# A change to a kernel

A Trainium2 kernel in raw Bass. Each change is traced through the code before it is run; then its result is given, and at the end why.

## The kernel

This version passes the check below. Lines that stand in the diff are not repeated here, as marked.

~~~python
from contextlib import ExitStack
import concourse.bass as bass
from concourse import mybir
F32 = mybir.dt.float32
F32R = mybir.dt.float32r
I32 = mybir.dt.int32
ALU = mybir.AluOpType
ACT = mybir.ActivationFunctionType
B, F, D = 512, 27, 128
DENSE, H1, H2 = 16, 512, 256
P = 128
STRIP = 32
# ... lines 13 to 38 stand in the diff
SLOTS = max(N_GATHERED)
AT_ID = [sum(N_GATHERED[:i]) for i in range(len(TILES))]
PER_BANK = BANK // P
GROUPS = [[range(g, min(g + PER_BANK, ng)) for g in range(0, ng, PER_BANK)] for ng in N_GATHERED]
TURN_BANKS = 2
K_STEPS = (F - 1) // 2
PAIRS = F * K_STEPS
BLOCKS = -(-(PAIRS + DENSE) // P)
PAIRS_IN = [min(P, PAIRS - c * P) for c in range(BLOCKS)]
K_IN = [min(P, PAIRS + DENSE - c * P) for c in range(BLOCKS)]
# ... lines 49 to 90 stand in the diff
        n = min(len(UNITS), used + MARK_BUFS)
# ... lines 92 to 98 stand in the diff
    with ctx:
        def sb(name, shape, dt=F32):
            return ctx.enter_context(nc.sbuf_tensor(name, shape, dt))
        def pb(name, shape):
            return ctx.enter_context(nc.psum_tensor(name, shape, F32))
        def sem(name):
            return ctx.enter_context(nc.semaphore(name))
        ids_sb = sb("ids_sb", [P, sum(N_GATHERED)], I32)
# ... lines 107 to 120 stand in the diff
        pairs = sb("pairs", [P, F, K_STEPS])
        pairs_flat = pairs[:, :, :].rearrange("p a k -> p (a k)")
        zT = sb("zT", [P, BLOCKS, B])
        w1_sb = sb("w1_sb", [P, BLOCKS, H1])
        w2_sb = sb("w2_sb", [P, M1, H2])
        small_sb = sb("small_sb", [P, M1 + M2 + M2])
        b1_sb, b2_sb, w3_sb = small_sb[:, 0:M1], small_sb[:, M1:M1 + M2], small_sb[:, M1 + M2:]
        h1T = sb("h1T", [P, M1, P])
        h2T = sb("h2T", [P, M2, P])
        y_sb = sb("y_sb", [1, B])
        ident = sb("ident", [P, P])
        turn_ps = pb("turn_ps", [P, TURN_BANKS, BANK])
        ids_ps = pb("ids_ps", [P, 2, BANK])
        gram_ps = pb("gram_ps", [P, STRIP, STRIP])
# ... lines 135 to 140 stand in the diff
        small_in = sem("small_in")
        dense_in = sem("dense_in")
        ident_zero = sem("ident_zero")
        ident_ready = sem("ident_ready")
        row_no_made = sem("row_no_made")
# ... lines 146 to 151 stand in the diff
        low_ready = sem("low_ready")
        spread = sem("spread")
        marked = sem("marked")
        marked_too = sem("marked_too")
        away_ready = sem("away_ready")
        marks_used = sem("marks_used")
        turned = sem("turned")
        taken = sem("taken")
        products = sem("products")
        regrouped = sem("regrouped")
        repeated = sem("repeated")
        early_ready = sem("early_ready")
        late_ready = sem("late_ready")
        paired = sem("paired")
        z_ready = sem("z_ready")
        l1_done = sem("l1_done")
        h1_ready = sem("h1_ready")
        l2_done = sem("l2_done")
        h2_ready = sem("h2_ready")
# ... lines 171 to 178 stand in the diff
            return turn_ps[:, e % (TURN_BANKS + 2 if e < FIRST_RING else TURN_BANKS), :]
        def mark_of(unit, c):
            n = JOBS[unit[0]][1]
            return marks[:, UNITS.index(unit) % MARK_BUFS, (c - unit[1]) * n:(c - unit[1] + 1) * n]
        def marks_of(unit):
            j, c0, c1 = unit
            return marks[:, UNITS.index(unit) % MARK_BUFS, 0:(c1 - c0) * JOBS[j][1]].rearrange(
                "p (c b) -> p c b", c=c1 - c0)
        def window(n, a0, a1):
            flat = gram[0:n, :, :].rearrange("p j i -> p (j i)")
            start = flat[:, (a0 + 1) * STRIP + a0:]
            return bass.AP(start.tensor, start.offset,
                           [list(start.ap[0]), [STRIP + 1, a1 - a0], [STRIP, K_STEPS]])
        block = ctx.enter_context(nc.Block())
        @block.sync
# ... lines 194 to 211 stand in the diff
        @block.gpsimd
        def _(pool):
            nc.gpsimd.memset(ident[:, :], 0.0).then_inc(ident_zero, 1)
# ... lines 215 to 222 stand in the diff
                for s in range(N_GATHERED[i]):
                    if i >= ROW_BUFS and s % PER_BANK == 0:
                        pool.wait_ge(turned, TURNS.index(("turn", i - ROW_BUFS, s // PER_BANK)) + 1)
                    nc.gpsimd.indirect_dma_start(
                        out=rows[0:n, i % ROW_BUFS, s, :], out_offset=None, in_=tables[PLACES[s]],
                        in_offset=bass.IndirectOffsetOnAxis(ap=ids_sb[0:n, AT_ID[i] + s:AT_ID[i] + s + 1], axis=0),
                    ).then_inc(row_in[i % ROW_BUFS][s], 16)
# ... lines 230 to 240 stand in the diff
                    if j >= 2:
                        pe.wait_ge(away_ready, j - 1)
                    nc.tensor.matmul(chain[:, j % 2, 0:n], pick[:, j, :], fids_r[:, b0:b0 + n],
                                     start=True, stop=True)
                if j >= 2:
                    pe.wait_ge(marked, through(BY_DVE, j - 2))
                nc.tensor.matmul(ids_ps[:, j % 2, 0:n], pick[:, j, :], fids_r[:, b0:b0 + n],
                                 start=True, stop=True).then_inc(spread, 1)
            def warm(times, bank):
                for _ in range(times):
                    nc.tensor.matmul(bank[:, 0:P], ident[:, :], ident[:, :], start=True, stop=True)
            pe.wait_ge(ident_ready, 1)
            warm(WARM_FIRST, turn_ps[:, 0, :])
            pe.wait_ge(fids_ready, 1)
            pe.wait_ge(pick_ready, 1)
            spread_ids(0)
            spread_ids(1)
            warm(WARM_SECOND, turn_ps[:, 0, :])
            pe.wait_ge(gram_cleared, 1)
# ... lines 260 to 273 stand in the diff
                        else:
                            pe.wait_ge(marked, BY_DVE.index(unit) + 1)
                        for c in range(c0, c1):
# ... lines 277 to 289 stand in the diff
                                                   rows[0:n, i % ROW_BUFS, s, :], ident[0:n, 0:n])
# ... lines 291 to 315 stand in the diff
                        last = nc.tensor.transpose(chain[0:PAIRS_IN[c], step[2], c * P:c * P + n],
                                                   pairs_flat[0:n, c * P:c * P + PAIRS_IN[c]],
                                                   ident[0:n, 0:n])
# ... lines 319 to 355 stand in the diff
                                                start=c == 0, stop=c == M2 - 1)
                    last.then_inc(l3_done, 1)
# ... lines 358 to 371 stand in the diff
                u = UNITS.index(unit)
                if c0 == 0:
# ... lines 374 to 393 stand in the diff
                        dve.wait_ge(late_ready, i)
                    nc.vector.transpose(gram[0:n, 0:F, :], gram_ps[0:n, :, 0:F].rearrange("p s j -> p j s"),
                                        ).then_inc(regrouped, 1)
                    dve.wait_ge(regrouped, i + 1)
                    if i >= 1:
                        dve.wait_ge(paired, 2 * i)
                    nc.vector.tensor_copy(pairs[0:n, 0:EARLY, :], window(n, 0, EARLY)).then_inc(early_ready, 1)
                elif kind == "pairs":
                    b0, n = TILES[i]
                    dve.wait_ge(paired, 2 * i + more[0] + 1)
                    for c in PART_BLOCKS[more[0]]:
                        last = nc.vector.tensor_copy(zT[0:PAIRS_IN[c], c, b0:b0 + n],
                                                     chain[0:PAIRS_IN[c], more[0], c * P:c * P + n])
# ... lines 407 to 449 stand in the diff
                    turns += 1
                    act.wait_ge(turned, turns)
# ... lines 452 to 458 stand in the diff
                                   gram[0:n, 0:K_STEPS, K_STEPS:F]).then_inc(repeated, 1)
                    act.wait_ge(repeated, i + 1)
# ... lines 461 to 478 stand in the diff
                    nc.scalar.copy(y_sb[0:1, b0:b0 + n], chain[0:1, 0, 0:n]).then_inc(y_ready, 1)
def kernel(**inputs):
    import concourse.bacc as bacc
    import numpy as np
    from concourse.bass_utils import run_bass_kernel_spmd
    order = []
    for a in range(F):
        for k in range(1, K_STEPS + 1):
            low, high = sorted((PLACES[a], PLACES[(a + k) % F]))
            order.append(high * (high - 1) // 2 + low)
    order += range(PAIRS, PAIRS + DENSE)
    ids = np.asarray(inputs["ids"])
    w1 = np.asarray(inputs["W_top1"])
# ... lines 492 to 498 stand in the diff
        "small": np.concatenate([x.reshape(-1, P).T for x in (b1, b2, w3)], axis=1),
        "denseT": np.ascontiguousarray(np.asarray(inputs["dense_ctx"]).T),
    }
    nc = bacc.Bacc("TRN2", target_bir_lowering=False, num_devices=1)
    at = {n: nc.dram_tensor(n, a.shape, mybir.dt.from_np(a.dtype), kind="ExternalInput").ap()
          for n, a in arrays.items()}
    out = nc.dram_tensor("y", (1, B), F32, kind="ExternalOutput").ap()
    build(nc, at["ids"], at["found_ids"], [at[f"tbl_{f}"] for f in range(F)],
          at["w1"], at["w2"], at["small"], at["denseT"], out)
    result = run_bass_kernel_spmd(nc, [arrays], core_ids=[0])
    return result.results[0]["y"].reshape(B, 1)
~~~

## The check

Each version is built for the chip and then run in the instruction-level simulator with its race detector on. The run must end, and the outputs must be finite and agree with the reference within bounds. A version can fail by a data race, a semaphore race, a deadlock, NaN or inf, wrong values, a read of memory that it has not written, or a refusal by the build. The simulator fills memory that was never written with NaN and refuses most reads of bytes that still belong to an earlier tile.

## Change 1, to the kernel above

~~~diff
--- before.py
+++ after.py
@@ -13,26 +13,35 @@
 BANK = 512
 M1, M2 = H1 // P, H2 // P
 TILES = [(b, P) for b in range(0, B, P)]
-ROWS, ROWS_EACH = 1000, 8
-TP = ROWS // ROWS_EACH
+TP = 125
 TP_EVEN = TP // 16 * 16
-FOUND = [(1, 0), (2, 0), (8, 0), (12, 0), (15, 0), (17, 128), (18, 128), (22, 128), (23, 128), (25, 256)]
-JOBS = [(s0, B - s0) for _, s0 in FOUND]
+FOUND = [(1, 0, 8), (2, 0, 8), (8, 0, 8), (12, 0, 8), (15, 0, 8), (17, 0, 8),
+         (18, 128, 8), (22, 128, 8), (23, 128, 8), (25, 128, 8), (0, 128, 10), (3, 128, 10)]
+JOBS = [(s0, B - s0) for _, s0, _ in FOUND]
+CHUNKS = [c for _, _, c in FOUND]
+MOST = max(CHUNKS)
 NEEDED = [len([1 for s0, _ in JOBS if s0 <= b0]) for b0, _ in TILES]
 MARK_SIZE = 1024
 def chunks(n):
     return 1 << (MARK_SIZE // n).bit_length() - 1
-UNITS = [(j, c, c + chunks(n)) for j, (_, n) in enumerate(JOBS) for c in range(0, ROWS_EACH, chunks(n))]
+UNITS = [(j, c, c + chunks(n)) for j, (_, n) in enumerate(JOBS) for c in range(0, CHUNKS[j], chunks(n))]
+def units_of(j):
+    return [u for u in UNITS if u[0] == j]
+HALF = [units_of(j)[(len(units_of(j)) + 1) // 2][1] for j in range(len(JOBS))]
+def chunks_in(j, h):
+    return (0, HALF[j]) if h == 0 else (HALF[j], CHUNKS[j])
+def units_in(j, h):
+    return [u for u in units_of(j) if (u[1] >= HALF[j]) == bool(h)]
 HELPED = 4
-BY_ACT = [u for u in UNITS if u[0] < HELPED and u[2] == ROWS_EACH]
+BY_ACT = [u for u in UNITS if u[0] < HELPED and u[2] == CHUNKS[u[0]]]
 BY_DVE = [u for u in UNITS if u not in BY_ACT]
 MB = 8
 MARK_BUFS, RAW_BUFS, SPLIT_BUFS, ROW_BUFS = MB, 3, 3, 2
-def units_of(j):
-    return [u for u in UNITS if u[0] == j]
 def through(units, j):
     return len([u for u in units if u[0] <= j])
-PLACES = [f for f in range(F) if f not in [x for x, _ in FOUND]] + [f for f, _ in FOUND[::-1]]
+def highs(j, h):
+    return h + 1 if j == 0 else j + 2
+PLACES = [f for f in range(F) if f not in [x for x, _, _ in FOUND]] + [f for f, _, _ in FOUND[::-1]]
 def place_of(j):
     return F - 1 - j
 N_GATHERED = [F - n for n in NEEDED]
@@ -49,42 +58,43 @@
 DENSE_AT = PAIRS_IN[-1]
 PART_BLOCKS = [[0], list(range(1, BLOCKS))]
 EARLY = P // K_STEPS + 1
-WARM_ROWS = 6
-WARM = 5
-WARM_FIRST = 4
-WARM_SECOND = 5
+WARM_FIRST = 8
+WARM_SECOND = 6
+GRAM_PARTS = 4
 def steps():
     turns = [[("turn", i, g) for g in range(len(GROUPS[i]))] for i in range(len(TILES))]
+    halves = [("find", j, h) for j in range(NEEDED[0], len(JOBS)) for h in range(2)]
+    def gram(i, between):
+        out = []
+        for q in range(GRAM_PARTS):
+            out += [("gram", i, q)] + between[q]
+        return out
+    def l1(i):
+        return [("l1", i, m) for m in range(M1)]
+    def l2(i):
+        return [("l2", i, m) for m in range(M2)]
     order = []
-    first = NEEDED[0]
-    for j in range(first):
-        order += [("find", j), turns[0].pop(0)]
-    order += turns[0][:-1] + turns[0][-1:]
-    for i in range(len(TILES)):
-        t = turns[i + 1] if i + 1 < len(TILES) else []
-        lo, hi = NEEDED[i], NEEDED[min(i + 1, len(TILES) - 1)]
-        cut = [lo + (hi - lo) * x // 3 for x in range(4)]
-        f = [[("find", j) for j in range(cut[x], cut[x + 1])] for x in range(3)]
-        l2 = [("l2", i - 1)] if 0 < i < len(TILES) - 1 else []
-        l3 = [("l3", i - 1)] if i else []
-        if i + 1 < len(TILES):
-            order += [("gram", i, 0)] + t[:1] + [("gram", i, 1)] + l2 + f[0] + t[1:2] + l3
-        else:
-            order += [("gram", i, 0)] + l3 + [("gram", i, 1)]
-        if i + 1 == len(TILES):
-            order += [("warm", WARM)]
-        order += [("pairs", i, 0)] + t[2:3] + [("pairs", i, 1)] + f[1]
-        if i + 2 < len(TILES):
-            order += t[3:4] + f[2] + t[4:] + [("l1", i)]
-        else:
-            order += [("l1", i)] + t[3:4] + [("l2", i)] + t[4:]
-    order += [("l3", i)]
+    for j in range(NEEDED[0]):
+        order += [("find", j, 0), ("find", j, 1)] + turns[0][j:j + 1]
+    order += turns[0][NEEDED[0]:]
+    h, t = halves, turns[1]
+    order += gram(0, [h[0:1], h[1:2], h[2:3], h[3:4]])
+    order += t[0:1] + [("pairs", 0, 0), ("pairs", 0, 1)] + h[4:5] + l1(0) + h[5:6] + t[1:2] + h[6:9] + t[2:3] + h[9:]
+    order += t[3:]
+    t = turns[2]
+    order += gram(1, [[("l2", 0, 0)], [("l2", 0, 1)], t[0:1], t[1:2]])
+    order += [("l3", 0)] + t[2:3] + [("pairs", 1, 0), ("pairs", 1, 1)] + t[3:]
+    t = turns[3]
+    order += gram(2, [[x] for x in l1(1)])
+    order += t[0:1] + l2(1) + [("pairs", 2, 0), ("pairs", 2, 1)] + t[1:2] + [("l3", 1)] + t[2:3] + l1(2) + t[3:]
+    order += gram(3, [[("l2", 2, 0)], [("l2", 2, 1)], [("l3", 2)], []])
+    order += [("pairs", 3, 0), ("pairs", 3, 1)] + l1(3) + l2(3) + [("l3", 3)]
     return order
 STEPS = steps()
-RING = [s for s in STEPS if s[0] in ("find", "turn")]
+RING = [s for s in STEPS if s[0] == "turn" or s[0] == "find" and s[2] == 1]
 FIRST_RING = len([s for s in STEPS[:STEPS.index(("gram", 0, 0))] if s in RING])
-LAST_FIRST_TURN = ("turn", 0, len(GROUPS[0]) - 1)
 TURNS = [s for s in STEPS if s[0] == "turn"]
+CHAIN = [(s, 0 if s[0] == "l3" else s[2] % 2) for s in STEPS if s[0] in ("pairs", "l1", "l2", "l3")]
 def marks_order():
     made, used, before = 0, 0, []
     for s in STEPS:
@@ -92,7 +102,7 @@
         before.append(UNITS[made:n])
         made = max(made, n)
         if s[0] == "find":
-            used += len(units_of(s[1]))
+            used += len(units_in(s[1], s[2]))
     return before
 def build(nc, ids, found_ids, tables, w1, w2, small, denseT, out):
     ctx = ExitStack()
@@ -107,14 +117,14 @@
         rows = sb("rows", [P, ROW_BUFS, SLOTS, D])
         rowsT = sb("rowsT", [P, B * F])
         rowsT_f = rowsT[:, :].rearrange("p (b f) -> p f b", f=F)
-        raw = sb("raw", [TP, RAW_BUFS, ROWS_EACH * D])
-        high = sb("high", [TP, SPLIT_BUFS, ROWS_EACH * D], F32R)
-        low = sb("low", [TP, SPLIT_BUFS, ROWS_EACH * D], F32R)
+        raw = sb("raw", [TP, RAW_BUFS, MOST * D])
+        high = sb("high", [TP, SPLIT_BUFS, MOST * D], F32R)
+        low = sb("low", [TP, SPLIT_BUFS, MOST * D], F32R)
         fids = sb("fids", [len(FOUND), B], I32)
-        fids_r = sb("fids_r", [len(FOUND), B], F32R)
-        pick = sb("pick", [len(FOUND), len(FOUND), P], F32R)
-        row_no_i = sb("row_no_i", [P, ROWS_EACH], I32)
-        row_no = sb("row_no", [P, ROWS_EACH])
+        fids_r = sb("fids_r", [P, B], F32R)
+        pick = sb("pick", [P, len(FOUND), P], F32R)
+        row_no_i = {c: sb(f"row_no_i{c}", [P, c], I32) for c in sorted(set(CHUNKS))}
+        row_no = {c: sb(f"row_no{c}", [P, c]) for c in sorted(set(CHUNKS))}
         away = sb("away", [TP, MARK_SIZE])
         marks = sb("marks", [TP, MARK_BUFS, MARK_SIZE], F32R)
         gram = sb("gram", [P, F + K_STEPS, STRIP])
@@ -135,6 +145,7 @@
         chain = pb("chain", [P, 2, BANK])
         ids_in = sem("ids_in")
         fids_in = sem("fids_in")
+        first_half_in = [sem(f"first_half_in{h}") for h in range(2)]
         raw_in = [sem(f"raw_in{r}") for r in range(RAW_BUFS)]
         w1_in = sem("w1_in")
         w2_in = sem("w2_in")
@@ -146,6 +157,7 @@
         row_no_ready = sem("row_no_ready")
         gram_cleared = sem("gram_cleared")
         pick_ready = sem("pick_ready")
+        fids_cleared = sem("fids_cleared")
         fids_ready = sem("fids_ready")
         row_in = [[sem(f"row_in{r}_{s}") for s in range(SLOTS)] for r in range(ROW_BUFS)]
         high_ready = sem("high_ready")
@@ -171,8 +183,10 @@
         l3_done = sem("l3_done")
         y_ready = sem("y_ready")
         out_done = sem("out_done")
+        def ring_at(step):
+            return RING.index(step[:2] + (1,) if step[0] == "find" else step)
         def ring_bank(step):
-            e = RING.index(step)
+            e = ring_at(step)
             if e < FIRST_RING and e % (TURN_BANKS + 2) >= TURN_BANKS:
                 at = (e % (TURN_BANKS + 2) - TURN_BANKS) * STRIP // 2
                 return gram_ps[:, at:at + STRIP // 2, :].rearrange("p g j -> p (g j)")
@@ -194,18 +208,30 @@
         def _(sp):
             sp.dma_start(ids_sb[:, :], ids).then_inc(ids_in, 16)
             sp.dma_start(fids[:, :], found_ids).then_inc(fids_in, 16)
-            for k, (f, _) in enumerate(FOUND):
+            for k, (f, _, c) in enumerate(FOUND):
                 if k >= RAW_BUFS:
-                    sp.wait_ge(low_ready, k - RAW_BUFS + 1)
-                whole = tables[f].rearrange("(p r) d -> p (r d)", r=ROWS_EACH)
-                for p0, p1 in ((0, TP_EVEN), (TP_EVEN, TP)):
-                    sp.dma_start(raw[p0:p1, k % RAW_BUFS, :], whole[p0:p1, :]).then_inc(raw_in[k % RAW_BUFS], 16)
+                    sp.wait_ge(low_ready, 2 * (k - RAW_BUFS + 1))
+                whole = tables[f].rearrange("(p r) d -> p (r d)", r=c)
+                if k == 0:
+                    for h in range(2):
+                        d0, d1 = (x * D for x in chunks_in(k, h))
+                        sp.dma_start(raw[TP_EVEN:TP, k, d0:d1], whole[TP_EVEN:TP, d0:d1]).then_inc(first_half_in[h], 16)
+                else:
+                    for p0, p1 in ((0, TP_EVEN), (TP_EVEN, TP)):
+                        sp.dma_start(raw[p0:p1, k % RAW_BUFS, 0:c * D],
+                                     whole[p0:p1, :]).then_inc(raw_in[k % RAW_BUFS], 16)
                 if k == 1:
                     sp.dma_start(small_sb[:, :], small).then_inc(small_in, 16)
-            sp.dma_start(zT[DENSE_AT:DENSE_AT + DENSE, BLOCKS - 1, :], denseT).then_inc(dense_in, 16)
-            for c in range(BLOCKS):
-                sp.dma_start(w1_sb[0:K_IN[c], c, :], w1[c * P:c * P + K_IN[c], :]).then_inc(w1_in, 16)
-            sp.dma_start(w2_sb[:, :, :], w2.rearrange("(m p) n -> p m n", p=P)).then_inc(w2_in, 16)
+                if k == 4:
+                    sp.dma_start(zT[DENSE_AT:DENSE_AT + DENSE, BLOCKS - 1, :], denseT).then_inc(dense_in, 16)
+                if 4 <= k < 4 + BLOCKS:
+                    c = k - 4
+                    whole_16 = K_IN[c] // 16 * 16
+                    for p0, p1 in ((0, whole_16), (whole_16, K_IN[c])):
+                        if p1 > p0:
+                            sp.dma_start(w1_sb[p0:p1, c, :], w1[c * P + p0:c * P + p1, :]).then_inc(w1_in, 16)
+                if k == 4 + BLOCKS:
+                    sp.dma_start(w2_sb[:, :, :], w2.rearrange("(m p) n -> p m n", p=P)).then_inc(w2_in, 16)
             sp.wait_ge(y_ready, len(TILES))
             sp.dma_start(out, y_sb[:, :]).then_inc(out_done, 16)
             sp.wait_ge(out_done, 16)
@@ -215,8 +241,9 @@
             pool.wait_ge(ident_zero, 1)
             nc.gpsimd.affine_select(out=ident[:, :], in_=ident[:, :], compare_op=ALU.not_equal, fill=1.0,
                                     base=0, pattern=[[-1, P]], channel_multiplier=1).then_inc(ident_ready, 1)
-            nc.gpsimd.iota(row_no_i[:, :], pattern=[[1, ROWS_EACH]], base=0,
-                           channel_multiplier=ROWS_EACH).then_inc(row_no_made, 1)
+            for c in row_no_i:
+                nc.gpsimd.iota(row_no_i[c][:, :], pattern=[[1, c]], base=0,
+                               channel_multiplier=c).then_inc(row_no_made, 1)
             for i, (_, n) in enumerate(TILES):
                 if i == 0:
                     pool.wait_ge(ids_in, 16)
@@ -230,11 +257,25 @@
         @block.tensor
         def _(pe):
             def use_ring(step):
-                e = RING.index(step)
+                e = ring_at(step)
                 banks = TURN_BANKS + 2 if e < FIRST_RING else TURN_BANKS
                 if e >= banks:
                     pe.wait_ge(taken, e - banks + 1)
                 return ring_bank(step)
+            def chain_free(step):
+                at = [s for s, _ in CHAIN].index(step)
+                before = [s for s, bank in CHAIN[:at] if bank == CHAIN[at][1]]
+                if not before:
+                    return
+                kind, i, *part = before[-1]
+                if kind == "pairs":
+                    pe.wait_ge(z_ready, 2 * i + part[0] + 1)
+                elif kind == "l1":
+                    pe.wait_ge(h1_ready, M1 * i + part[0] + 1)
+                elif kind == "l2":
+                    pe.wait_ge(h2_ready, M2 * i + part[0] + 1)
+                else:
+                    pe.wait_ge(y_ready, i + 1)
             def spread_ids(j):
                 b0, n = JOBS[j]
                 if j < HELPED:
@@ -260,14 +301,15 @@
             in_ring = 0
             for step in STEPS:
                 kind, i = step[:2]
-                in_ring += kind in ("find", "turn")
+                in_ring += step in RING
                 if kind == "find":
                     _, n = JOBS[i]
-                    bank = use_ring(step)
-                    pe.wait_ge(low_ready, i + 1)
-                    for unit in units_of(i):
+                    half = step[2]
+                    bank = use_ring(step) if half == 0 else ring_bank(step)
+                    pe.wait_ge(low_ready, 2 * i + half + 1)
+                    for unit in units_in(i, half):
                         _, c0, c1 = unit
-                        if c1 == ROWS_EACH and i + 2 < len(JOBS):
+                        if c1 == CHUNKS[i] and i + 2 < len(JOBS):
                             spread_ids(i + 2)
                         if unit in BY_ACT:
                             pe.wait_ge(marked_too, BY_ACT.index(unit) + 1)
@@ -277,13 +319,11 @@
                             for part in (high, low):
                                 last = nc.tensor.matmul(
                                     bank[:, 0:n], part[:, i % SPLIT_BUFS, c * D:(c + 1) * D], mark_of(unit, c),
-                                    start=c == 0 and part is high, stop=c == ROWS_EACH - 1 and part is low)
+                                    start=c == 0 and part is high, stop=c == CHUNKS[i] - 1 and part is low)
                         last.then_inc(marks_used, 1)
                 elif kind == "turn":
                     n = TILES[i][1]
                     bank = use_ring(step)
-                    if step == LAST_FIRST_TURN:
-                        warm(WARM_ROWS, bank)
                     for m, s in enumerate(GROUPS[i][step[2]]):
                         pe.wait_ge(row_in[i % ROW_BUFS][s], 16 * (i // ROW_BUFS + 1))
                         last = nc.tensor.transpose(bank[:, m * n:(m + 1) * n],
@@ -291,25 +331,24 @@
                     last.then_inc(turned, 1)
                 elif kind == "gram":
                     b0, n = TILES[i]
-                    half = step[2]
-                    if half == 0:
+                    part = step[2]
+                    if part == 0:
                         pe.wait_ge(taken, in_ring)
                         if i >= 1:
                             pe.wait_ge(regrouped, i)
-                    for g in range(half * STRIP // 2, (half + 1) * STRIP // 2):
+                    for g in range(part * STRIP // GRAM_PARTS, (part + 1) * STRIP // GRAM_PARTS):
                         for s in range(n // STRIP):
                             at = (b0 + s * STRIP + g) * F
                             places = rowsT[:, at:at + F]
                             last = nc.tensor.matmul(gram_ps[s * STRIP:s * STRIP + F, g, 0:F], places, places,
                                                     start=True, stop=True)
-                    if half == 1:
+                    if part == GRAM_PARTS - 1:
                         last.then_inc(products, 1)
                 elif kind == "pairs":
                     n = TILES[i][1]
+                    chain_free(step)
                     if step[2] == 0:
                         pe.wait_ge(early_ready, i + 1)
-                        if i >= 1:
-                            pe.wait_ge(y_ready, i)
                     else:
                         pe.wait_ge(late_ready, i + 1)
                     for c in PART_BLOCKS[step[2]]:
@@ -319,37 +358,35 @@
                     last.then_inc(paired, 1)
                 elif kind == "l1":
                     b0, n = TILES[i]
-                    if i == 0:
-                        pe.wait_ge(w1_in, 16 * BLOCKS)
+                    m = step[2]
+                    if i == 0 and m == 0:
+                        pe.wait_ge(w1_in, 16 * (BLOCKS + 1))
                         pe.wait_ge(dense_in, 16)
-                    for m in range(M1):
-                        if m >= 2:
-                            pe.wait_ge(h1_ready, M1 * i + m - 1)
-                        for c in range(BLOCKS):
-                            if m == 0 and c < 2:
-                                pe.wait_ge(z_ready, 2 * i + c + 1)
-                            last = nc.tensor.matmul(chain[:, m % 2, m * P:m * P + n],
-                                                    w1_sb[0:K_IN[c], c, m * P:(m + 1) * P],
-                                                    zT[0:K_IN[c], c, b0:b0 + n],
-                                                    start=c == 0, stop=c == BLOCKS - 1)
-                        last.then_inc(l1_done, 1)
+                    chain_free(step)
+                    for c in range(BLOCKS):
+                        if m == 0 and c < 2:
+                            pe.wait_ge(z_ready, 2 * i + c + 1)
+                        last = nc.tensor.matmul(chain[:, m % 2, m * P:m * P + n],
+                                                w1_sb[0:K_IN[c], c, m * P:(m + 1) * P],
+                                                zT[0:K_IN[c], c, b0:b0 + n],
+                                                start=c == 0, stop=c == BLOCKS - 1)
+                    last.then_inc(l1_done, 1)
                 elif kind == "l2":
                     n = TILES[i][1]
-                    if i == 0:
+                    m = step[2]
+                    if i == 0 and m == 0:
                         pe.wait_ge(w2_in, 16)
-                    pe.wait_ge(h1_ready, M1 * i + M1 - 1)
-                    for m in range(M2):
-                        for c in range(M1):
-                            if m == 0 and c == M1 - 1:
-                                pe.wait_ge(h1_ready, M1 * i + M1)
-                            last = nc.tensor.matmul(chain[:, m % 2, m * P:m * P + n],
-                                                    w2_sb[:, c, m * P:(m + 1) * P], h1T[:, c, 0:n],
-                                                    start=c == 0, stop=c == M1 - 1)
-                        last.then_inc(l2_done, 1)
-                elif kind == "warm":
-                    warm(i, turn_ps[:, 0, :])
+                    chain_free(step)
+                    for c in range(M1):
+                        if m == 0:
+                            pe.wait_ge(h1_ready, M1 * i + c + 1)
+                        last = nc.tensor.matmul(chain[:, m % 2, m * P:m * P + n],
+                                                w2_sb[:, c, m * P:(m + 1) * P], h1T[:, c, 0:n],
+                                                start=c == 0, stop=c == M1 - 1)
+                    last.then_inc(l2_done, 1)
                 elif kind == "l3":
                     n = TILES[i][1]
+                    chain_free(step)
                     for c in range(M2):
                         pe.wait_ge(h2_ready, M2 * i + c + 1)
                         last = nc.tensor.matmul(chain[0:1, 0, 0:n], w3_sb[:, c:c + 1], h2T[:, c, 0:n],
@@ -358,14 +395,23 @@
         @block.vector
         def _(dve):
             nc.vector.memset(gram_ps[:, :, :], 0.0).then_inc(gram_cleared, 1)
+            nc.vector.memset(fids_r[:, :].bitcast(F32), 0.0).then_inc(fids_cleared, 1)
             dve.wait_ge(ident_ready, 1)
-            nc.vector.tensor_copy(pick[:, :, :], ident[0:len(FOUND), 0:len(FOUND)].rearrange("p (k o) -> p k o", o=1)
-                                  .to_broadcast([len(FOUND), len(FOUND), P])).then_inc(pick_ready, 1)
-            dve.wait_ge(row_no_made, 1)
-            nc.vector.tensor_copy(row_no[:, :], row_no_i[:, :]).then_inc(row_no_ready, 1)
+            nc.vector.tensor_copy(pick[:, :, :], ident[:, 0:len(FOUND)].rearrange("p (k o) -> p k o", o=1)
+                                  .to_broadcast([P, len(FOUND), P])).then_inc(pick_ready, 1)
+            dve.wait_ge(row_no_made, len(row_no))
+            for c in row_no:
+                nc.vector.tensor_copy(row_no[c][:, :], row_no_i[c][:, :]).then_inc(row_no_ready, 1)
+            dve.wait_ge(fids_cleared, 1)
             dve.wait_ge(fids_in, 16)
-            nc.vector.tensor_copy(fids_r[:, :], fids[:, :]).then_inc(fids_ready, 1)
-            dve.wait_ge(row_no_ready, 1)
+            nc.vector.tensor_copy(fids_r[0:len(FOUND), :], fids[:, :]).then_inc(fids_ready, 1)
+            dve.wait_ge(row_no_ready, len(row_no))
+            def subtract(j, h):
+                dve.wait_ge(high_ready, highs(j, h))
+                d0, d1 = (x * D for x in chunks_in(j, h))
+                nc.vector.tensor_tensor(low[:, j % SPLIT_BUFS, d0:d1], raw[:, j % RAW_BUFS, d0:d1],
+                                        high[:, j % SPLIT_BUFS, d0:d1].bitcast(F32),
+                                        ALU.subtract).then_inc(low_ready, 1)
             def mark(unit):
                 j, c0, c1 = unit
                 n = JOBS[j][1]
@@ -374,20 +420,17 @@
                     dve.wait_ge(spread, j + 1)
                 if u >= MARK_BUFS:
                     dve.wait_ge(marks_used, u - MARK_BUFS + 1)
-                which = row_no[0:TP, c0:c1].rearrange("p (c o) -> p c o", o=1)
+                which = row_no[CHUNKS[j]][0:TP, c0:c1].rearrange("p (c o) -> p c o", o=1)
                 index = ids_ps[0:TP, j % 2, 0:n].rearrange("p (o b) -> p o b", o=1)
                 nc.vector.tensor_tensor(marks_of(unit), index.to_broadcast([TP, c1 - c0, n]),
                                         which.to_broadcast([TP, c1 - c0, n]), ALU.is_equal).then_inc(marked, 1)
-                if c0 == 0:
-                    dve.wait_ge(high_ready, j + 1)
-                    nc.vector.tensor_tensor(low[:, j % SPLIT_BUFS, :], raw[:, j % RAW_BUFS, :],
-                                            high[:, j % SPLIT_BUFS, :].bitcast(F32),
-                                            ALU.subtract).then_inc(low_ready, 1)
+                if c0 in (0, HALF[j]):
+                    subtract(j, int(c0 != 0))
             for (kind, i, *more), units in zip(STEPS, marks_order()):
                 for unit in units:
                     if unit in BY_DVE:
                         mark(unit)
-                if kind == "gram" and more[0] == 1:
+                if kind == "gram" and more[0] == GRAM_PARTS - 1:
                     n = TILES[i][1]
                     dve.wait_ge(products, i + 1)
                     if i >= 1:
@@ -407,43 +450,56 @@
                     last.then_inc(z_ready, 1)
         @block.scalar
         def _(act):
+            first = tables[FOUND[0][0]].rearrange("(p r) d -> p (r d)", r=CHUNKS[0])
+            for h in range(2):
+                d0, d1 = (x * D for x in chunks_in(0, h))
+                act.dma_start(raw[0:TP_EVEN, 0, d0:d1], first[0:TP_EVEN, d0:d1]).then_inc(first_half_in[h], 16)
             def split(k):
-                act.wait_ge(raw_in[k % RAW_BUFS], 32 * (k // RAW_BUFS + 1))
+                if k >= RAW_BUFS:
+                    act.wait_ge(raw_in[k % RAW_BUFS], 32 * (k // RAW_BUFS + (k % RAW_BUFS > 0)))
+                else:
+                    act.wait_ge(raw_in[k], 32)
                 if k >= SPLIT_BUFS:
                     act.wait_ge(marks_used, through(UNITS, k - SPLIT_BUFS))
-                nc.scalar.copy(high[:, k % SPLIT_BUFS, :], raw[:, k % RAW_BUFS, :]).then_inc(high_ready, 1)
+                nc.scalar.copy(high[:, k % SPLIT_BUFS, 0:CHUNKS[k] * D],
+                               raw[:, k % RAW_BUFS, 0:CHUNKS[k] * D]).then_inc(high_ready, 1)
             def mark(unit):
                 j, c0, c1 = unit
                 n = JOBS[j][1]
                 u = UNITS.index(unit)
                 if j == 0:
-                    act.wait_ge(row_no_ready, 1)
+                    act.wait_ge(row_no_ready, len(row_no))
                 act.wait_ge(spread, j + 1)
                 if j >= 1:
                     act.wait_ge(marked_too, j)
                 for c in range(c0, c1):
                     last = nc.scalar.activation(away[:, (c - c0) * n:(c - c0 + 1) * n], chain[0:TP, j % 2, 0:n],
-                                                ACT.Abs, bias=row_no[0:TP, c:c + 1], scale=-1.0)
+                                                ACT.Abs, bias=row_no[CHUNKS[j]][0:TP, c:c + 1], scale=-1.0)
                 last.then_inc(away_ready, 1)
                 act.wait_ge(away_ready, j + 1)
                 if u >= MARK_BUFS:
                     act.wait_ge(marks_used, u - MARK_BUFS + 1)
                 nc.scalar.activation(marks[:, u % MARK_BUFS, 0:(c1 - c0) * n], away[:, 0:(c1 - c0) * n], ACT.Relu,
                                      bias=1.0, scale=-1.0).then_inc(marked_too, 1)
-            split(0)
+            for h in range(2):
+                act.wait_ge(first_half_in[h], 32)
+                d0, d1 = (x * D for x in chunks_in(0, h))
+                nc.scalar.copy(high[:, 0, d0:d1], raw[:, 0, d0:d1]).then_inc(high_ready, 1)
             turns = 0
             for step, units in zip(STEPS, marks_order()):
                 kind, i = step[:2]
                 for unit in units:
-                    if unit[1] == 0 and unit[0] + 1 < len(JOBS):
+                    if unit[1] == 0 and unit[0] + 1 < SPLIT_BUFS:
                         split(unit[0] + 1)
                     if unit in BY_ACT:
                         mark(unit)
-                if kind == "find":
+                if kind == "find" and step[2] == 1:
                     b0, n = JOBS[i]
                     act.wait_ge(marks_used, through(UNITS, i))
                     nc.scalar.copy(rowsT_f[:, place_of(i), b0:b0 + n],
                                    ring_bank(step)[:, 0:n]).then_inc(taken, 1)
+                    if i + SPLIT_BUFS < len(JOBS):
+                        split(i + SPLIT_BUFS)
                 elif kind == "turn":
                     b0, n = TILES[i]
                     group = GROUPS[i][step[2]]
@@ -452,7 +508,7 @@
                     src = ring_bank(step)[:, 0:len(group) * n]
                     nc.scalar.copy(rowsT_f[:, group[0]:group[-1] + 1, b0:b0 + n],
                                    src.rearrange("p (f b) -> p f b", b=n)).then_inc(taken, 1)
-                elif kind == "gram" and step[2] == 1:
+                elif kind == "gram" and step[2] == GRAM_PARTS - 1:
                     n = TILES[i][1]
                     act.wait_ge(regrouped, i + 1)
                     nc.scalar.copy(gram[0:n, F:F + K_STEPS, K_STEPS:F],
@@ -461,18 +517,18 @@
                     nc.scalar.copy(pairs[0:n, EARLY:F, :], window(n, EARLY, F)).then_inc(late_ready, 1)
                 elif kind == "l1":
                     n = TILES[i][1]
-                    if i == 0:
+                    m = step[2]
+                    if i == 0 and m == 0:
                         act.wait_ge(small_in, 16)
-                    for m in range(M1):
-                        act.wait_ge(l1_done, M1 * i + m + 1)
-                        nc.scalar.activation(h1T[:, m, 0:n], chain[:, m % 2, m * P:m * P + n], ACT.Relu,
-                                             bias=b1_sb[:, m:m + 1]).then_inc(h1_ready, 1)
+                    act.wait_ge(l1_done, M1 * i + m + 1)
+                    nc.scalar.activation(h1T[:, m, 0:n], chain[:, m % 2, m * P:m * P + n], ACT.Relu,
+                                         bias=b1_sb[:, m:m + 1]).then_inc(h1_ready, 1)
                 elif kind == "l2":
                     n = TILES[i][1]
-                    for m in range(M2):
-                        act.wait_ge(l2_done, M2 * i + m + 1)
-                        nc.scalar.activation(h2T[:, m, 0:n], chain[:, m % 2, m * P:m * P + n], ACT.Relu,
-                                             bias=b2_sb[:, m:m + 1]).then_inc(h2_ready, 1)
+                    m = step[2]
+                    act.wait_ge(l2_done, M2 * i + m + 1)
+                    nc.scalar.activation(h2T[:, m, 0:n], chain[:, m % 2, m * P:m * P + n], ACT.Relu,
+                                         bias=b2_sb[:, m:m + 1]).then_inc(h2_ready, 1)
                 elif kind == "l3":
                     b0, n = TILES[i]
                     act.wait_ge(l3_done, i + 1)
@@ -492,7 +548,7 @@
     b1, b2, w3 = (np.asarray(inputs[n]) for n in ("b_top1", "b_top2", "W_top3"))
     arrays = {
         "ids": np.concatenate([ids[b0:b0 + n, PLACES[:ng]] for (b0, n), ng in zip(TILES, N_GATHERED)], axis=1),
-        "found_ids": np.ascontiguousarray(ids[:, [f for f, _ in FOUND]].T),
+        "found_ids": np.ascontiguousarray(ids[:, [f for f, _, _ in FOUND]].T),
         **{f"tbl_{f}": np.asarray(inputs[f"tbl_{f}"]) for f in range(F)},
         "w1": np.ascontiguousarray(w1[order]),
         "w2": np.asarray(inputs["W_top2"]),
~~~

### Trace

1. Hunks in order:
- Constants: FOUND grows to 12 jobs with a chunk count each; HALF, halves of finds, `highs`.
- `steps()`: rewritten with four gram parts and single l1/l2 steps; RING counts a find at half 1; CHAIN is new.
- Buffers: raw/high/low widen to 1280; fids_r and pick span 128 partitions; row_no becomes a dict.
- Semaphores: `first_half_in`, `fids_cleared`.
- SP: table 0 arrives in halves (part on ACT's queue), and w1, w2, dense are spread over the table loop.
- Pool: one iota per chunk count.
- PE: `ring_at`, `chain_free`, half finds, gram parts.
- DVE: memset of fids_r, `subtract` per half.
- ACT: two DMAs, new `split` waits and position, l1/l2 per m.
- Host: `found_ids` unpacking.

2. Numbers. MARK_SIZE//n is 2 for n=512 and 384, so a unit holds 2 chunks. Jobs 0..9 have 4 units and HALF 4; jobs 10, 11 have 5 units and HALF 6. NEEDED is 6,12,12,12, N_GATHERED 21,15,15,15, and groups per tile 6,4,4,4. Positions `F-1-j` run 26..15, while tile 0 gathers 0..20 and finds 21..26, so rowsT is complete. The table shapes are not printed; 125*8 and 125*10 rows are what the views require.

3. Does every half get its subtract? It fires at `c0 in (0, HALF[j])`, but only in DVE's mark. BY_ACT holds only the units ending at chunk 8 of jobs 0..3, (6,8); units (0,2) and (4,6) are DVE's. For job 10 the units at 0 and 6 are DVE's. low_ready is therefore 2j+h+1 in order, as PE waits.

4. Table counts. Table 0 gives each `first_half_in[h]` 16 from SP and 16 from ACT; ACT waits 32, the full total. The partitions 0:112 and 112:125 are disjoint. raw_in[0] starts at k=3: split(3) waits 32*(1+0)=32, split(6) 64, split(9) 96. raw_in[1]: split(1) 32, split(4) 64. These match. high_ready is 2 after job 0 and j+2 after job j, equal to `highs`.

5. Can raw or high be overwritten early? SP for k=3 waits low_ready 2, both halves of job 0, which follow the high copies reading raw. split(k) waits marks_used through job k-3, and those matmuls follow the subtract that read high. DVE writes low after the split. Closed.

6. Does moving split to after find(i,1) deadlock DVE? For i up to 8, before find(i,1) the marks reach 8 units past those used: the rest of i, all of i+1, two of i+2. Trip 0: jobs 0, 1 are marked first, with split(1) and split(2) beside them. Trip 6: at gram(0,1), used=26 and units 32, 33 of job 8 wait for spread 9, issued in find(6,1). PE reaches it through gram part 1 and low_ready 14, already met. At gram(0,3), units 36, 37 wait for spread 10 from find(7,1), which needs nothing from the later regroup; its ring wait, at half 0, is taken 12. Job 10 waits for spread 11 in find(8,1), behind l1(0), which DVE's earlier z copies and ACT serve. No cycle.

7. Ring order with split finds: find 6 is e=12, find 7 13, turn(1,0) 14, find 8 15, turn(1,1) 16, find 9 17, turn(1,2) 18, find 10 19, find 11 20, turn(1,3) 21. find(10,0) runs before turn(1,2) but takes bank 1 after `taken` 18, so entry 17 has been copied; turn 18 uses bank 0. ACT copies in index order. Does a foreign start=True clear an open find bank? gram, l1 and spread use gram_ps, chain and ids_ps. The Trainium skill's PSUM page limits such a clear to the output's own bank, so the find's sum survives. gram(0,0) waits taken 12, which frees the gram_ps ring banks; gram(1,0) waits 22.

8. chain banks: pairs part and m alternate by %2; l3 is on 0. l1(0,0) waits z_ready 1, l1(0,1) z_ready 2, l1(0,2) h1_ready 1. l2(0,0) follows l1(0,2): h1_ready 3. l3(0) waits h2_ready 1 and then 2; pairs(1,0) waits y_ready 1. l3(1) comes after pairs(2,0) on bank 0: z_ready 5, from DVE's pairs step. l1(2,0) waits y_ready 2, pairs(3,0) y_ready 3. The first pairs waits on nothing, but spread's chain reads ended at marked_too 4, which PE awaited in job 3.

9. Tile 2's interleave: ACT reaches gram(2,3) after handling l1(1,0..2), and its regrouped 3 comes from PE's gram part 3, ahead of l1(1,3). PE's l1(1,2) needs h1_ready 5, given earlier. In tile 3, l2(2) and l3(2) precede gram(3,3) on both engines. Closed.

10. h1T and h2T reuse: l1(1) follows l2(0) on PE, l1(2) follows l2(1), and l1(3) follows l2(2); l2(2) follows l3(1). ACT writes after l1_done or l2_done. The Trainium skill's TensorE page says matmuls start and complete in program order, so the old reads are over.

11. Weights: K_IN is 128,128,111, so w1 makes 1+1+2=4 DMAs, and 16*(3+1)=64 is waited for. dense goes at k=4 to partitions 95:111, w2 at k=7 of 12. z copies stop at partition 95 of block 2.

12. New bytes: pick copies ident[:,0:12] broadcast to 128 partitions, zero below row 12. fids_r is memset to 0 over 128 partitions, then rows 0:12 are copied after `fids_cleared`; PE waits fids_ready. No NaN enters the longer contraction. Is a memset through `.bitcast(F32)` accepted for an operand read as F32R? The Trainium skill does not say; zero needs no rounding, and `high` is read through the same bitcast. This stays a small builder risk. row_no_made and row_no_ready are both awaited at 2.

13. Space: the visible tiles sum near 199,000 bytes per partition: rowsT 55,296, raw/high/low 46,080, marks 32,768, rows 21,504, the rest about 43,300. The Trainium skill's SBUF page gives about 208 KiB usable, 212,992, so about 14 KB remains.

14. Gathers: for i=2, slots 0..14 map to groups 0..3 of tile 0, all in TURNS. Removed warm names have no printed user left.

15. Forecast: no fault is found. The riskiest new access is the half-built find bank held across gram and turn(1,2), closed by use_ring's `pe.wait_ge(taken, e - banks + 1)`. Residual doubts are the bitcast memset and unseen table sizes. A pass is expected.

Verdict before the run: it passes the check (chance of passing: 80 in 100).

### Result

The version passed the check. It also gave the right result on a Trainium2 chip.

## Why change 1 passed

A near version deadlocked:

~~~text
DeadlockException: Deadlock detected!
simulate(): machine quiescent with 30 timeline(s) still parked — deadlock:
  Core 0: PE waits for ACT, ACT waits for PE.
  Core 0: PE is stuck at I-753 (Matmult, kernel.py:369): h1_ready (Sem178) is 0 and must be >= 1. ACT I-1791 (Activation, kernel.py:522) would add 1, but comes 2 instructions after I-1788, where ACT is stuck; 15 more instructions would add to it.
  Core 0: ACT is stuck at I-1788 (TensorCopy, kernel.py:464): marks_used (Sem167) is 34 and must be >= 36. PE I-765 (Matmult, kernel.py:320) would add 1, but comes 10 instructions after I-753, where PE is stuck; 15 more instructions would add to it.
[cut]
~~~

From that version to this one:

~~~diff
--- before.py
+++ after.py
@@ -490,5 +490,5 @@
                 kind, i = step[:2]
                 for unit in units:
-                    if unit[1] == 0 and unit[0] + 1 < len(JOBS):
+                    if unit[1] == 0 and unit[0] + 1 < SPLIT_BUFS:
                         split(unit[0] + 1)
                     if unit in BY_ACT:
@@ -499,4 +499,6 @@
                     nc.scalar.copy(rowsT_f[:, place_of(i), b0:b0 + n],
                                    ring_bank(step)[:, 0:n]).then_inc(taken, 1)
+                    if i + SPLIT_BUFS < len(JOBS):
+                        split(i + SPLIT_BUFS)
                 elif kind == "turn":
                     b0, n = TILES[i]
~~~

The place that broke in the near version is where ACT runs `split`. It waits `act.wait_ge(marks_used, through(UNITS, k - SPLIT_BUFS))`, and PE alone raises `marks_used`, inside finds that the new order interleaves with l1.

The near version ran `split(unit[0] + 1)` whenever the first unit of any job but the last came up in `marks_order`. Before l1(0,0), `used` is 34, so the list reaches units 40 and 41. Unit 40 opens job 10 and calls split(11), which waits for `through(UNITS, 8)` = 36. Units 34 and 35 are used only in find(8,1), which `steps()` puts after `l1(0)`. PE stops before that find: `chain_free` for l1(0,2) waits for `h1_ready` 1, which ACT adds after that split. The message prints these values: ACT at `marks_used` 34 of 36, PE at `h1_ready` 0 of 1. That the parked copy is split(11) follows from 36.

Here the early call is limited by `unit[0] + 1 < SPLIT_BUFS`, leaving splits 1 and 2, which have no `marks_used` wait. The others are `split(i + SPLIT_BUFS)`, straight after find(i,1)'s copy. That copy already follows `act.wait_ge(marks_used, through(UNITS, i))`, the same value, so the split's wait is already met. The rule comes from the code: no engine may wait on work that its partner issues only after a wait on that engine's later work.

The trace in hindsight. Step 6 decided the case: it asked whether the moved `split` deadlocks and ran the order around gram(0) and l1(0). It placed split after find(i,1) and find(8,1) behind l1(0), both true. Its account is incomplete: it says ACT serves l1(0), without showing that ACT reaches l1 free of split(11)'s wait for 36, or that find(i,1)'s copy has already awaited that value. Step 15 named the held find bank as the riskiest access; the near run points at the split's position instead.



The result settles the open doubts of steps 12 and 15: the build accepted the memset through `.bitcast(F32)`, and the unprinted table sizes fit the views.

To carry over. When finds are cut in half and layer steps put between the halves, check for each buffer-reuse wait on ACT that the PE work it needs comes before any PE wait on ACT's later steps. Here, issuing the split after a copy that already waits for the same count meets that.
